# A change to a kernel

A Trainium2 kernel in raw Bass. Each change is traced through the code before it is run; then its result is given, and at the end why.

## The inputs

The reference program's inputs, by name, type and shape:

~~~text
x: float32 [128, 128, 128]
adj: int32 [128, 128, 128]
nodemask: float32 [128, 128]
L0_gnn_W: float32 [128, 128]
L0_gnn_a: float32 [32]
L1_gnn_W: float32 [128, 128]
L1_gnn_a: float32 [256, 1]
L2_gnn_W_fwd: float32 [128, 128]
L2_gnn_W_bwd: float32 [128, 128]
L2_gnn_W_loop: float32 [128, 128]
L2_gnn_Wg_fwd: float32 [128, 128]
L2_gnn_Wg_bwd: float32 [128, 128]
L2_gnn_Wg_loop: float32 [128, 128]
L2_gnn_b_fwd: float32 [39, 128]
L2_gnn_b_bwd: float32 [39, 128]
L2_gnn_b_loop: float32 [1, 128]
L2_gnn_bg_fwd: float32 [39, 128]
L2_gnn_bg_bwd: float32 [39, 128]
L2_gnn_bg_loop: float32 [1, 128]
L3_gnn_Wq: float32 [4, 128, 32]
L3_gnn_Wk: float32 [4, 128, 32]
L3_gnn_Wv: float32 [4, 128, 32]
L3_gnn_Wo: float32 [128, 128]
L3_gnn_bo: float32 [128]
~~~

## The kernel

This version passes the check below. Parts that the changes do not touch are left out, as marked.

~~~python
import math
import concourse.bass as bass
from concourse import mybir
from contextlib import ExitStack
F32 = mybir.dt.float32
BF16 = mybir.dt.bfloat16
I32 = mybir.dt.int32
ALU = mybir.AluOpType
ACT = mybir.ActivationFunctionType
AX_X = mybir.AxisListType.X
B = 128
N = 128
D = 128
EPS = 1e-5
NG = 4
T = B // NG
RING = 4
BANK = 512
LOOP0, LOOP1 = 2, 30
def need(eng, sem, value):
    if isinstance(value, int) and value <= 0:
        return
    eng.wait_ge(sem, value)
# ... lines 24 to 54 left out
class Rows:
    def __init__(self, nc, sb, sem, L, stats, cut, half):
        self.nc, self.stats, self.cut, self.half, self.logs = nc, stats, cut, half, 0
        self.mean, self.rstd, self.nmr, self.d, self.v = (sb(f"{n}{L}", [N, B], F32) for n in ("mean", "rstd", "nmr", "dev", "var"))
        self.link, self.var, self.log, self.root, self.negate, self.done = (sem(f"rows{L}_{n}") for n in "link var log root negate done".split())
    def columns(self, portion):
        return slice(0, self.cut) if portion == 0 else slice(self.cut, B)
    def variance(self, dve, portion):
# ... lines 63 to 65 left out
        nc.vector.tensor_tensor(mean, me, mo, ALU.add).then_inc(self.link, 1)
        nc.vector.tensor_tensor(d, me, mo, ALU.subtract).then_inc(self.link, 1)
        nc.vector.tensor_tensor(v, ve, vo, ALU.add).then_inc(self.link, 1)
# ... lines 69 to 71 left out
        nc.vector.tensor_scalar(v, v, 1.0 / D, EPS, ALU.mult, ALU.add).then_inc(self.link, 1)
        dve.wait_ge(self.link, 8 * portion + 5)
        nc.vector.tensor_tensor(v, v, d, ALU.add).then_inc(self.var, 1)
    def roots(self, act, portion):
        nc, c = self.nc, self.columns(portion)
        self.logs += 1
        act.wait_ge(self.var, portion + 1)
        nc.scalar.activation(self.rstd[:, c], self.v[:, c], ACT.Ln).then_inc(self.log, 1)
        act.wait_ge(self.log, self.logs)
        nc.scalar.activation(self.rstd[:, c], self.rstd[:, c], ACT.Exp, scale=-0.5).then_inc(self.root, 1)
    def power(self, pool, portion):
        nc, c = self.nc, self.columns(portion)
        pool.wait_ge(self.var, portion + 1)
        nc.gpsimd.tensor_tensor(self.rstd[:, c], self.v[:, c], self.half[:, :].to_broadcast([N, c.stop - c.start]), ALU.pow).then_inc(self.root, 1)
    def refine_pool(self, pool, portion):
        nc, c = self.nc, self.columns(portion)
        r, d, v, mean = self.rstd[:, c], self.d[:, c], self.v[:, c], self.mean[:, c]
        pool.wait_ge(self.root, portion + 1)
# ... lines 90 to 93 left out
        nc.gpsimd.tensor_scalar(d, d, -0.5, 1.5, ALU.mult, ALU.add).then_inc(self.link, 1)
# ... lines 95 to 100 left out
    def refine(self, dve, portion):
        nc, c = self.nc, self.columns(portion)
        r, d, v = self.rstd[:, c], self.d[:, c], self.v[:, c]
        dve.wait_ge(self.root, portion + 1)
# ... lines 105 to 108 left out
        nc.vector.scalar_tensor_tensor(r, d, 1.5, r, ALU.add, ALU.mult).then_inc(self.link, 1)
        dve.wait_ge(self.link, 8 * portion + 8)
        nc.vector.scalar_tensor_tensor(self.nmr[:, c], self.mean[:, c], -1.0, r, ALU.mult, ALU.mult).then_inc(self.done, 1)
def constants(nc, sb, sem, pb, c, k):
# ... lines 113 to 136 left out
    block = Programs()
    block.made, block.ready1, block.ready2, block.ready3 = s["bydve"], made["ready1"], made["folded"], made["sane"]
# ... lines 139 to 150 left out
    def _(act):
        act.dma_start(k["ident"][:, :], c["ident"]).then_inc(s["loadedi"], 16)
# ... lines 153 to 199 left out
    def bounds(act):
# ... lines 201 to 203 left out
        act.wait_ge(s["byact"], made["log"])
        nc.scalar.activation(k["ebound"][:, :], k["ebound"][:, :], ACT.Exp, scale=0.5).then_inc(s["byact"], 1)
    def shifts(dve):
        dve.wait_ge(s["byact"], made["root"])
# ... lines 208 to 240 left out
    def excess(dve):
        dve.wait_ge(s["byact"], made["sized"])
        nc.vector.tensor_scalar(k["excess"][:, :], size[:, :], 1.01 * D * 32.0 ** -0.5, -50.0, ALU.mult, ALU.add).then_inc(s["bydve"], 1)
# ... lines 244 to 249 left out
    block.loads, block.loads_cast = loads, loads_cast
    block.products, block.scales, block.copies, block.norms, block.folds, block.folded, block.bounds, block.shifts = products, scales, copies, norms, folds, folded, bounds, shifts
    block.grams, block.blocks, block.product, block.keep, block.square = grams, blocks, product, keep, square
    block.lengths, block.total, block.sizes, block.excess = lengths, total, sizes, excess
    return block
def multi(nc, sb, sem, pb, k, yres, stats, rall, const, after, later, x_ngd, xt_dgn, adjt):
    H, hd, Q = 8, D // 8, 4
    w, we = hd + 1, D + 16
    S = [pb.pair(0), pb.pair(2)]
# ... lines 259 to 261 left out
    xt = sb("xt0", [D, RING, NG, N], F32)
    pp = sb("pp0", [N, NG, H, N], F32)
    xr = sb("x0", [N, RING, NG, D], F32)
    adj = sb("adj0", [N, RING, NG, N], I32)
# ... lines 266 to 283 left out
    xt_in, x_in, adj_in = ([sem(f"l0_{n}{r}") for r in range(RING)] for n in ("xt_in", "x_in", "adj_in"))
# ... lines 285 to 287 left out
    block = Programs()
    block.projected, block.rows, block.weighed, block.summed, block.turned, block.attended = s["we"], s["rw"], s["p"], s["ot"], s["tv"], s["q"]
    @block.sync
    def _(sp):
# ... lines 292 to 297 left out
        def load_adj(n, slot):
            need(sp, s["p"], NG * (n - 3))
            sp.dma_start(adj[:, slot, :, :], adjt[:, bass.ds(n * NG, NG), :]).then_inc(adj_in[slot], 16)
# ... lines 301 to 322 left out
    def _(pool):
# ... lines 324 to 350 left out
        def values(n, slot):
            need(pool, s["b"], n + 1)
            y = yv[:, slot % 2].rearrange("p (g h) c -> p g h c", g=NG)
            nc.gpsimd.tensor_tensor(y[:, :, :, 0:hd], wh[:, slot, :, 0:D].rearrange("p g (h d) -> p g h d", d=hd),
                                    y[:, :, :, hd:w].to_broadcast([N, NG, H, hd]), ALU.mult).then_inc(s["y"], 1)
# ... lines 356 to 360 left out
        def residual(n, slot, lap):
            need(pool, s["o"], n + 1)
            need(pool, x_in[slot], 16 * (lap + 1))
            nc.gpsimd.tensor_tensor(yres[:, bass.ds(n * NG, NG), :], oo[:, slot % 2].rearrange("p (g d) -> p g d", g=NG), xr[:, slot],
                                    ALU.add).then_inc(s["y_out"], 1)
        nc.gpsimd.memset(one[:, :], 1.0)
        nc.gpsimd.memset(parts[:, :, :], 0.0).then_inc(s["set"], 1)
# ... lines 368 to 374 left out
        def step(t, slot, lap):
            a1, a2, c0 = (slot + 1) % RING, (slot + 2) % RING, (slot - 1) % RING
# ... lines 377 to 397 left out
        block.tail = tail
    @block.scalar
    def _(act):
        def copy_we(n, half, slot, at=we_ps):
            need(act, s["we"], 2 * n + half + 1)
            need(act, s["y"], n - 3)
            nc.scalar.copy(wh[:, slot, 2 * half:2 * half + 2, :], at).then_inc(s["cp"], 1)
        def copy_shift(n, slot, at=b_col):
# ... lines 406 to 452 left out
        def step(t, slot, lap):
            a1, a3, c0 = (slot + 1) % RING, (slot + 3) % RING, (slot - 1) % RING
# ... lines 455 to 495 left out
    def _(dve):
# ... lines 497 to 500 left out
        def top_all(n, slot, at=b_zero):
# ... lines 502 to 513 left out
        def invert(n, slot):
            need(dve, s["tv"], 2 * n + 2)
            nc.vector.reciprocal(rall[:, bass.ds(n, 1), :], turned[:, slot % 2].rearrange("p (o r w) -> p o r w", o=1, w=32)[:, :, :, hd]).then_inc(s["rec"], 1)
# ... lines 517 to 526 left out
        nc.vector.memset(WE[:, :], 0.0).then_inc(s["set"], 1)
# ... lines 528 to 569 left out
        block.last = last
    @block.tensor
    def _(pe):
        def hidden(n, half, slot, lap, first=False):
# ... lines 574 to 585 left out
        def top_row(n, slot, at=b_row):
# ... lines 587 to 590 left out
            nc.tensor.matmul(at, top[:, slot % 2:slot % 2 + 1], k["identb"][:, :], start=True, stop=True,
                             skip_group_check=True).then_inc(s["br"], 1)
        def top_column(n, slot, at=b_col):
            need(pe, s["t1"], n + 1)
            nc.tensor.matmul(at, top1[0:1, slot % 2:slot % 2 + 1].to_broadcast([1, N]), shares[:, :], start=True, stop=True,
                             skip_group_check=True).then_inc(s["bc"], 1)
# ... lines 597 to 603 left out
        def scores(n, g, slot):
            need(pe, s["rw"], 2 * n + g // 2 + 1)
            need(pe, s["p"], NG * n + g - 1)
            for q in range(Q):
                for half in range(2):
                    at = slice(32 * (2 * (g % 2) + half), 32 * (2 * (g % 2) + half) + 32)
                    c = half * BANK + q * N
                    ins = nc.tensor.matmul(S[g % 2][:, c:c + N], rows[at, slot % 2, g // 2, (1 + q) * N:(2 + q) * N], rows[at, slot % 2, g // 2, 0:N],
                                           start=True, stop=True, skip_group_check=True)
            ins.then_inc(s["s"], 1)
        def attend(n, g, slot):
# ... lines 615 to 619 left out
            for half in range(2):
                c = (2 * (g % 2) + half) * N
                for h in range(4):
                    ins = nc.tensor.matmul(O[32 * h:32 * h + w, c:c + N], yv[:, slot % 2, g * H + 4 * half + h, :], pp[:, g, 4 * half + h, :],
                                           start=True, stop=True, skip_group_check=True)
            ins.then_inc(s["q"], 1)
        def turn(n, a):
            need(pe, s["ot"], 2 * n + a + 1)
            need(pe, s["tv"], 2 * n + a)
            for c in range(4):
                ins = nc.tensor.transpose(X[:, c * N:(c + 1) * N], ot[:, a, c * N:(c + 1) * N], k["ident"][:, :])
            ins.then_inc(s["tr"], 1)
        pe.wait_ge(s["set"], 2)
# ... lines 633 to 651 left out
        def step(t, slot, lap):
            a1, a3, c0 = (slot + 1) % RING, (slot + 3) % RING, (slot - 1) % RING
# ... lines 654 to 660 left out
            if in1:
                tiles(t + 1, 0, a1)
            if in3:
                top_row(t + 3, a3)
            if known(t) and t == T - 1:
                pe.wait_ge(s["rw"], 2 * T)
                later.transpose_x(0, 0)
# ... lines 668 to 675 left out
            if in1:
                scores(t + 1, 0, a1)
            attend(t, 2, slot)
            if known(t) and t == T - 1:
                pe.wait_ge(const.made, const.ready1)
                later.expand(0, 0)
            if in1:
                tiles(t + 1, 1, a1)
            if in4:
                hidden(t + 4, 1, slot, lap + 1)
            if in1:
                scores(t + 1, 1, a1)
# ... lines 688 to 693 left out
        later.transpose_x(1, 1)
        turn(T - 1, 1)
    return block
def single(nc, sb, sem, pb, k, yres, stats, const, before, after, rec, layer0, block, later, adjt):
    w, R8 = D + 1, 8
    XT, AB = pb[7], [pb[6], pb[2]]
    WE, Q = (pb.pair(b).rearrange("p (g f) -> p g f", g=NG)[:, :, 0:w] for b in (0, 4))
    adj = sb("adj1", [N, R8, NG, N], BF16)
    xr = sb("x1", [N, R8, NG, D], F32)
    xt = sb("xt1", [D, 2, NG * N], F32)
    cc = sb("cc1", [N, 2, NG], F32)
    yv = sb("yv1", [N, 2, NG, w], F32)
    pp = sb("pp1", [N, 2, NG * N], F32)
    oo = sb("oo1", [N, 2, NG * D], F32)
    ee = sb("ee1", [N, 2, NG * D], F32)
    s = {n: sem(f"l1_{n}") for n in "ln xt_tr xt ab a we bc y p q rec o e z y_out stats".split()}
    adj_in = [sem(f"l1_adj_in{r}") for r in range(R8)]
# ... lines 711 to 713 left out
    block.evacuated, block.weighed, block.valued, block.divided = s["xt"], s["p"], s["y"], s["o"]
    @block.gpsimd
    def _(pool):
        def load_adj(n, slot):
            need(pool, s["p"], n - 3)
            pool.dma_start(adj[:, slot, :, :], adjt[:, bass.ds(n * NG, NG), :]).then_inc(adj_in[slot], 16)
        def residual(n, slot):
            need(pool, s["z"], n + 1)
            nc.gpsimd.tensor_tensor(yres[:, bass.ds(n * NG, NG), :], oo[:, slot % 2].rearrange("p (g d) -> p g d", g=NG), xr[:, slot],
                                    ALU.add).then_inc(s["y_out"], 1)
# ... lines 724 to 727 left out
        block.load_first = load_first
# ... lines 729 to 736 left out
        block.tail = lambda: residual(T - 1, (T - 1) % R8)
        return rest
    @block.scalar
    def _(act):
        def normalize(n, slot, first=0, last=NG):
# ... lines 742 to 748 left out
            if last == NG:
                ins.then_inc(s["ln"], 1)
        def evac_xt(n, slot):
            need(act, s["xt_tr"], n + 1)
# ... lines 753 to 766 left out
        block.normalize, block.evac_xt, block.column_exp, block.row_exp = normalize, evac_xt, column_exp, row_exp
        def step(t, slot, lap):
# ... lines 769 to 772 left out
            if not known(t) or t + 4 < T:
                normalize(t + 4, (slot + 4) % R8, 0, 2)
            if not known(t) or t + 2 < T:
                column_exp(t + 2, (slot + 2) % R8)
            if not known(t) or t + 4 < T:
                normalize(t + 4, (slot + 4) % R8, 2, NG)
# ... lines 779 to 786 left out
            if known(t) and t == T - 3:
                const.lengths(act)
                later.normalize_half(0, 0)
            if known(t) and t == T - 2:
                const.sizes(act)
                later.normalize_half(1, 1)
                nc.scalar.preload_act_table_set("exp_and_others")
                later.evac_xt(0, 0)
            if known(t) and t == T - 1:
                later.evac_xt(1, 1)
                later.normalize_half(2, 2)
        def rest():
            normalize(2, 2, 0, 2)
            column_exp(1, 1)
            normalize(2, 2, 2)
            row_exp(1, 1)
            normalize(3, 3)
            steps(act, step, end, R8)
            elu(T - 1, (T - 1) % R8)
            later.tanh(0, 0)
        return rest
    @block.vector
    def _(dve):
        def values(n, slot):
            need(dve, s["bc"], n + 1)
            y = yv[:, slot % 2]
            nc.vector.scalar_tensor_tensor(y[:, :, 0:D], WE[:, :, 0:D], 1.0, y[:, :, D:w].to_broadcast([N, NG, D]),
                                           ALU.add, ALU.mult).then_inc(s["y"], 1)
        def weights(n, slot, lap):
            need(dve, s["a"], n + 1)
            need(dve, adj_in[slot], 16 * (lap + 1))
            need(dve, s["q"], n - 1)
            for g in range(NG):
                ins = nc.vector.scalar_tensor_tensor(pp[:, slot % 2, g * N:(g + 1) * N], AB[slot % 2][:, g * N:(g + 1) * N],
                                                     cc[:, slot % 2, g:g + 1], adj[:, slot, g, :], ALU.max, ALU.mult)
            ins.then_inc(s["p"], 1)
        def denominators(n, slot):
            need(dve, s["q"], n + 1)
            nc.vector.reciprocal(rec[:, bass.ds(n, 1), :], Q[:, :, D].rearrange("p (o g) -> p o g", o=1)).then_inc(s["rec"], 1)
        def divide(n, slot):
            need(dve, s["rec"], n + 1)
            need(dve, s["y_out"], n - 1)
            nc.vector.tensor_tensor(oo[:, slot % 2, :].rearrange("p (g d) -> p g d", d=D), Q[:, :, 0:D],
                                    rec[:, bass.ds(n, 1), :].rearrange("p o g -> p g o").to_broadcast([N, NG, D]),
# ... lines 831 to 841 left out
        block.values = values
# ... lines 843 to 845 left out
        block.weights = weights_first
        def step(t, slot, lap):
# ... lines 848 to 862 left out
            if known(t) and t >= T - 2:
                later.normalize(t - T + 3, t - T + 3)
            denominators(t, slot)
# ... lines 866 to 872 left out
            if known(t) and t == T - 3:
                later.normalize(0, 0)
# ... lines 875 to 882 left out
        block.last = last
        return rest
    @block.tensor
    def _(pe):
        def transpose_x(n, slot):
            need(pe, s["ln"], n + 1)
            need(pe, s["xt"], n)
            for g in range(NG):
                ins = nc.tensor.transpose(XT[:, g * N:(g + 1) * N], xr[:, slot, g, :], k["ident"][:, :])
            ins.then_inc(s["xt_tr"], 1)
        def expand(n, slot):
# ... lines 894 to 896 left out
            for g in range(NG):
                ins = nc.tensor.matmul(WE[:, g, :], xt[:, slot % 2, g * N:(g + 1) * N], k["w1e"][:, :], start=True, stop=True,
                                       skip_group_check=True)
# ... lines 900 to 902 left out
        def attend(n, slot):
# ... lines 904 to 906 left out
            for g in range(NG):
                ins = nc.tensor.matmul(Q[:, g, :], pp[:, slot % 2, g * N:(g + 1) * N], yv[:, slot % 2, g, :],
                                       start=True, stop=True, skip_group_check=True)
# ... lines 910 to 913 left out
        block.transpose_x, block.expand = transpose_x, expand_first
        def step(t, slot, lap):
            if known(t) and t == T - 1:
                later.hidden(0, 0)
                pe.wait_ge(s["p"], T)
                later.transpose_x(1, 1)
# ... lines 920 to 931 left out
            if known(t) and t == T - 2:
                const.total(pe)
                later.transpose_x(0, 0, XT)
# ... lines 935 to 941 left out
def relational(nc, sb, sem, pb, k, yres, stats, const, before, after, adjbad, layer1, block, later, adj_mgn):
# ... lines 943 to 945 left out
    xt = sb("xt2", [D, 2, NG, N], F32)
    adj = sb("adj2", [N, RING, NG, N], F32)
    th = sb("th2", [N, 2, NG, D], F32)
    vv = sb("vv2", [N, 2, NG, D], F32)
    sq = sb("sq2", [N, NG * N], BF16)
    s = {n: sem(f"l2_{n}") for n in "ln ln2 xt_tr xt hg tanh v o y_out check stats".split()}
    adj_in = [sem(f"l2_adj_in{r}") for r in range(RING)]
    block.evacuated, block.valued, block.finished = s["xt"], s["v"], s["y_out"]
    @block.gpsimd
    def _(pool):
        def load_adj(n, slot):
            need(pool, s["o"], n - 3)
            need(pool, s["check"], n - 3)
            pool.dma_start(adj[:, slot % RING, :, :], adj_mgn[:, bass.ds(n * NG, NG), :]).then_inc(adj_in[slot % RING], 16)
# ... lines 960 to 973 left out
    def _(act):
# ... lines 975 to 982 left out
        def evac_xt(n, slot):
            at = pb[7] if known(n) and n == 0 else PT
            need(act, s["xt_tr"], n + 1)
            need(act, s["hg"], n - 1)
            nc.scalar.activation(xt[:, slot % 2].rearrange("p g n -> p (g n)"), at[:, :], ACT.Identity, bias=k["ident"][:, D - 1:D],
# ... lines 988 to 993 left out
        def check(n, slot, lap):
            need(act, adj_in[slot % RING], 16 * (2 * lap + slot // RING + 1))
            need(act, s["check"], n)
            nc.scalar.activation(sq[:, :], adj[:, slot % RING].rearrange("p g n -> p (g n)"), ACT.Square, bias=k["minushalf"][:, :],
                                 accum_out=adjbad[:, bass.ds(n, 1)]).then_inc(s["check"], 1)
        block.normalize_half, block.evac_xt, block.tanh = normalize_half, evac_xt, tanh
        def step(t, slot, lap):
            a0, a1 = (slot + 2) % R8, (slot + 1) % R8
# ... lines 1002 to 1005 left out
            if not known(t) or t + 1 < T:
                tanh(t + 1, a1)
            if known(t) and t == T - 2:
                nc.scalar.preload_act_table_set("natural_log_exp_and_others")
                later.evac_xt(0, 0)
            check(t, slot, lap)
            if known(t) and t == T - 1:
                later.evac_q(0, 0)
# ... lines 1014 to 1019 left out
    def _(dve):
        def normalize(n, slot):
# ... lines 1022 to 1027 left out
            ins.then_inc(s["ln"], 1)
        def values(n, slot):
# ... lines 1030 to 1032 left out
            nc.vector.scalar_tensor_tensor(vv[:, slot % 2], th[:, slot % 2], 1.0, h, ALU.add, ALU.mult).then_inc(s["v"], 1)
        def finish(n, slot):
            need(dve, s["o"], n + 1)
            nc.vector.scalar_tensor_tensor(yres[:, bass.ds(n * NG, NG), :], O[slot % 2].rearrange("p (g d) -> p g d", g=NG), 0.0,
                                           xr[:, slot, :, :], ALU.max, ALU.add).then_inc(s["y_out"], 1)
# ... lines 1038 to 1044 left out
        block.normalize = normalize
        def step(t, slot, lap):
# ... lines 1047 to 1049 left out
            if known(t) and t == T - 4:
                after.refine(dve, 0)
            if not known(t) or t >= 1:
                finish(t - 1, (slot - 1) % R8)
            if not known(t) or t + 3 < T:
                normalize(t + 3, (slot + 3) % R8)
            if not known(t) or t + 1 < T:
                values(t + 1, (slot + 1) % R8)
            if known(t) and t >= T - 3:
# ... lines 1059 to 1065 stand in the diff
                layer1.last()
                const.excess(dve)
            if known(t) and t == 4:
                before.refine(dve, 1)
            if known(t) and t == 8:
                later.set_tiles()
        def rest():
            values(0, 0)
            steps(dve, step, 26, R8, 10)
# ... lines 1075 to 1080 left out
        block.last, block.variance = last, variance
        return rest
    @block.tensor
    def _(pe):
        def transpose_x(n, slot, at=PT):
            need(pe, s["ln"], n + 1)
            need(pe, s["ln2"], n + 1)
            need(pe, s["xt"], n)
            for g in range(NG):
                ins = nc.tensor.transpose(at[:, g * N:(g + 1) * N], xr[:, slot, g, :], k["ident"][:, :])
            ins.then_inc(s["xt_tr"], 1)
        def hidden(n, slot):
            need(pe, s["xt"], n + 1)
            need(pe, s["v"], n - 1)
            for g in range(NG):
                out = HG[slot % 2][:, g * 2 * D:(g + 1) * 2 * D]
                ins = nc.tensor.matmul(out, xt[:, slot % 2, g, :], k["w2b"][:, :], start=True, stop=True, skip_group_check=True)
            ins.then_inc(s["hg"], 1)
        def gather(n, slot, lap):
            need(pe, adj_in[slot % RING], 16 * (2 * lap + slot // RING + 1))
            need(pe, s["v"], n + 1)
            need(pe, s["y_out"], n - 1)
            for g in range(NG):
                ins = nc.tensor.matmul(O[slot % 2][:, g * D:(g + 1) * D], adj[:, slot % RING, g, :], vv[:, slot % 2, g, :], start=True, stop=True,
                                       skip_group_check=True)
# ... lines 1106 to 1110 left out
        block.transpose_x, block.hidden = transpose_x, hidden_first
        def step(t, slot, lap):
# ... lines 1113 to 1116 left out
            if known(t) and t == T - 2:
                pe.wait_ge(s["xt"], T)
                later.transpose_x(0, 0)
            if known(t) and t == T - 1:
                later.queries(0, 0)
                later.keys(0, 0)
                later.transpose_x(1, 1)
# ... lines 1124 to 1127 left out
        return rest
def heads(nc, sb, sem, pb, k, yres, stats, const, before, rsum, layer2, block, end, adjt, out_ngd):
    H, E = 4, 32
    SCALE = E ** -0.5
    S = [pb[3], pb[6], pb[4], pb[5]]
    XV, QO, KD, WF = pb[2], pb[0], pb[1], pb[7]
    pp = sb("pp3", [N, 2, H, NG * N], F32)
    qt = sb("qt3", [D, 2, NG * N], F32)
    kt = sb("kt3", [D, 2, NG * N], F32)
# ... lines 1137 to 1144 stand in the diff
    va = sb("va3", [N, 2, NG * D], F32)
    both = sb("both3", [N, 2, NG, 2], F32)
    apart = sb("apart3", [N, 2, NG], F32)
    var = sb("var3", [N, 2, NG], F32)
    inv = sb("inv3", [N, 2, NG], F32)
    eps = sb("eps3", [N, 1], F32)
    out_done = sem("l3_out_done")
# ... lines 1152 to 1158 stand in the diff
    def _(sp):
        def store(n):
            sp.wait_ge(s["out"], n + 1)
            sp.dma_start(out_ngd[:, bass.ds(n * NG, NG), :], yres[:, bass.ds(n * NG, NG), :]).then_inc(out_done, 16)
        with sp.Fori(0, T) as n:
            store(n)
        sp.wait_ge(out_done, 16 * T)
# ... lines 1166 to 1176 stand in the diff
            need(pool, s["ln"], n + 1)
            need(pool, s["y_out"], n - 1)
            nc.gpsimd.tensor_tensor(xb[:, slot % 2], xr[:, slot], k["bo"][:, :].rearrange("p (o d) -> p o d", o=1).to_broadcast([N, NG, D]),
                                    ALU.add).then_inc(s["xb"], 1)
# ... lines 1181 to 1188 stand in the diff
            load_adj(1, 1)
            steps(pool, step, 26)
        return rest
    @block.scalar
    def _(act):
        def evac_xt(n, slot):
            need(act, s["xt_tr"], n + 1)
            need(act, s["v"], n - 1)
            nc.scalar.copy(xt[:, slot % 2, :], XV[:, :]).then_inc(s["xt"], 1)
        def evac_q(n, slot):
            need(act, s["q"], n + 1)
            need(act, s["s"], n - 1)
            nc.scalar.copy(qt[:, slot % 2, :], QO[:, :]).then_inc(s["qt"], 1)
        def evac_v(n, slot):
            need(act, s["v"], n + 1)
            need(act, s["o"], n - 1)
            nc.scalar.copy(va[:, slot % 2, :], XV[:, :]).then_inc(s["va"], 1)
        def exps(n, h, slot):
            if h == 0:
                need(act, s["s"], n + 1)
                need(act, s["den"], n - 1)
            nc.scalar.activation(pp[:, slot % 2, h], S[h][:, :], ACT.Exp, bias=k["nobound"][:, :],
                                 scale=SCALE).then_inc(s["p"], 1)
        def reciprocals(n, slot):
            need(act, s["den"], n + 1)
            need(act, s["rec"], n)
            nc.scalar.activation(lden[:, :], KD[:, :], ACT.Ln, scale=rise[:, :]).then_inc(s["log"], 1)
            need(act, s["log"], n + 1)
            need(act, s["on"], n - 1)
            nc.scalar.activation(rec[:, slot % 2, :], lden[:, :], ACT.Exp, scale=-1.0, bias=k["excess"][:, :],
                                 accum_out=rsum[:, bass.ds(n, 1)]).then_inc(s["rec"], 1)
        def roots(n, slot):
            need(act, s["var"], n + 1)
            nc.scalar.activation(var[:, slot % 2], var[:, slot % 2], ACT.Ln, bias=eps[:, :], scale=1.0 / D).then_inc(s["lvar"], 1)
            need(act, s["lvar"], n + 1)
            nc.scalar.activation(inv[:, slot % 2], var[:, slot % 2], ACT.Exp, scale=-0.5).then_inc(s["root"], 1)
        block.evac_xt, block.evac_q = evac_xt, evac_q
# ... lines 1226 to 1243 left out
        def rest():
            evac_xt(1, 1)
            act.wait_ge(const.made, const.ready3)
            nc.scalar.activation(rise[:, :], k["excess"][:, :], ACT.Exp).then_inc(s["rise"], 1)
            evac_v(0, 0)
            act.wait_ge(s["set"], 1)
            act.wait_ge(s["rise"], 1)
# ... lines 1251 to 1254 left out
    def _(dve):
        def normalize(n, slot):
            need(dve, s["xb"], n - 3)
            need(dve, s["xt_tr"], n - 3)
            if known(n):
                dve.wait_ge(before.done, 1)
            for g in range(NG):
                at = n * NG + g
                ins = nc.vector.tensor_scalar(xr[:, slot, g, :], yres[:, bass.ds(at, 1), :].rearrange("p o d -> p (o d)"),
                                              before.mean[:, bass.ds(at, 1)], before.rstd[:, bass.ds(at, 1)], ALU.subtract, ALU.mult)
            ins.then_inc(s["ln"], 1)
        def evac_k(n, slot):
# ... lines 1267 to 1276 stand in the diff
            need(dve, s["w"], n - 1)
            nc.vector.tensor_tensor(on[:, slot % 2, :], QO[:, :], rec[:, slot % 2, :], ALU.mult).then_inc(s["on"], 1)
        def finish(n, slot):
            need(dve, s["w"], n + 1)
            need(dve, s["xb"], n + 1)
            nc.vector.tensor_tensor(yres[:, bass.ds(n * NG, NG), :], WF[:, :].rearrange("p (g d) -> p g d", g=NG),
                                    xb[:, slot % 2], ALU.add).then_inc(s["y_out"], 1)
        def statistics(n, slot):
            need(dve, s["y_out"], n + 1)
# ... lines 1286 to 1290 left out
        def moments(n, slot):
            need(dve, s["link"], 3 * n + 1)
            st = stats[:, bass.ds(n * NG, NG), :]
            a, b, v = both[:, slot % 2], apart[:, slot % 2], var[:, slot % 2]
            nc.vector.tensor_tensor(b, st[:, :, 1], st[:, :, 4], ALU.subtract).then_inc(s["link"], 1)
            nc.vector.tensor_tensor(a, st[:, :, 1:3], st[:, :, 4:6], ALU.add).then_inc(s["link"], 1)
            need(dve, s["link"], 3 * n + 3)
            nc.vector.scalar_tensor_tensor(b, b, D / 4.0, b, ALU.mult, ALU.mult).then_inc(s["sq"], 1)
            nc.vector.tensor_scalar(a[:, :, 0], a[:, :, 0], 0.5, None, ALU.mult).then_inc(s["half"], 1)
            need(dve, s["sq"], n + 1)
            nc.vector.tensor_tensor(v, a[:, :, 1], b, ALU.add).then_inc(s["var"], 1)
        def result(n, slot):
            need(dve, s["root"], n + 1)
            need(dve, s["half"], n + 1)
            for g in range(NG):
                y = yres[:, bass.ds(n * NG + g, 1), :].rearrange("p o d -> p (o d)")
# ... lines 1307 to 1316 stand in the diff
            in3 = not known(t) or t + 3 < T
            inc = not known(t) or t >= 1
# ... lines 1319 to 1329 stand in the diff
                normalize(t + 3, a3)
            if not known(t) or t >= 2:
                result(t - 2, (slot - 2) % RING)
            if known(t) and t == 0:
                layer2.variance()
            if known(t) and t == 1:
                before.refine(dve, 1)
            if known(t) and t == T - 5:
                end.first(dve)
# ... lines 1339 to 1351 left out
    def _(pe):
        def transpose_x(n, slot):
            need(pe, s["ln"], n + 1)
            need(pe, s["xt"], n)
            need(pe, s["va"], n - 1)
            for g in range(NG):
                ins = nc.tensor.transpose(XV[:, g * N:(g + 1) * N], xr[:, slot, g, :], k["ident"][:, :])
            ins.then_inc(s["xt_tr"], 1)
        def queries(n, slot):
            need(pe, s["xt"], n + 1)
            need(pe, s["on"], n - 1)
            nc.tensor.matmul(QO[:, :], k["w3q"][:, :], xt[:, slot % 2, :], start=True, stop=True).then_inc(s["q"], 1)
        def keys(n, slot):
            need(pe, s["xt"], n + 1)
            need(pe, s["log"], n - 1)
            nc.tensor.matmul(KD[:, :], k["w3k"][:, :], xt[:, slot % 2, :], start=True, stop=True).then_inc(s["kk"], 1)
        def vals(n, slot):
            need(pe, s["xt"], min(n + 2, T) if known(n) else n + 2)
            for g in range(NG):
                ins = nc.tensor.matmul(XV[:, g * D:(g + 1) * D], xt[:, slot % 2, g * N:(g + 1) * N], k["w3v"][:, :],
# ... lines 1372 to 1394 stand in the diff
                for h in range(H):
                    ins = nc.tensor.matmul(QO[h * E:(h + 1) * E, g * N:(g + 1) * N], va[:, slot % 2, g * D + h * E:g * D + (h + 1) * E],
# ... lines 1397 to 1402 stand in the diff
                                       skip_group_check=True)
            ins.then_inc(s["den"], 1)
        def project(n, slot):
            need(pe, s["on"], n + 1)
            need(pe, s["y_out"], n)
            for g in range(NG):
                ins = nc.tensor.matmul(WF[:, g * D:(g + 1) * D], on[:, slot % 2, g * N:(g + 1) * N], k["w3ot"][:, :],
                                       start=True, stop=True)
            ins.then_inc(s["w"], 1)
# ... lines 1412 to 1414 left out
        block.transpose_x, block.queries, block.keys = transpose_x, queries_first, keys
        def step(t, slot, lap):
            a1, a2, c0 = (slot + 1) % RING, (slot + 2) % RING, (slot - 1) % RING
            in1 = not known(t) or t + 1 < T
            in2 = not known(t) or t + 2 < T
            inc = not known(t) or t >= 1
            scores(t, slot)
            if in2:
                transpose_x(t + 2, a2)
            if in1:
                keys(t + 1, a1)
            if inc:
                project(t - 1, c0)
# ... lines 1428 to 1435 stand in the diff
            pe.wait_ge(layer2.finished, T)
            steps(pe, step, 26)
            project(T - 1, (T - 1) % RING)
        return rest
class General:
    def __init__(self, nc, sb, pb, k, c, out_ngd):
        self.nc, self.pb, self.k, self.c, self.out = nc, pb, k, c, out_ngd
        self.adji = sb("g_adji", [N, N], I32)
        self.adjti = sb("g_adjti", [N, N], I32)
# ... lines 1445 to 1447 left out
        self.xt = sb("g_xt", [D, N], F32)
        self.y = sb("g_y", [N, D], F32)
        self.mask = sb("g_mask", [N, N], F32)
        self.fill = sb("g_fill", [N, N], F32)
        self.wh = sb("g_wh", [N, D], F32)
        self.qt = sb("g_qt", [D, N], F32)
        self.kt = sb("g_kt", [D, N], F32)
# ... lines 1455 to 1510 left out
    def dve_edges(self, dve, op, value):
        nc = self.nc
        self.link(nc.vector.tensor_scalar(self.mask[:, :], self.adjf[:, :], value, None, op))
        self.link(nc.vector.tensor_scalar(self.fill[:, :], self.mask[:, :], -1.0, 3e38, ALU.add, ALU.mult))
    def dve_softmax(self, dve, scores, slope, scale):
# ... lines 1516 to 1519 left out
        self.link(nc.vector.tensor_tensor(e[:, :], e[:, :], self.mask[:, :], ALU.mult))
        self.link(nc.vector.tensor_tensor(e[:, :], e[:, :], self.fill[:, :], ALU.add))
        self.link(nc.vector.reduce_max(sm[:, 0:1], e[:, :], AX_X))
        self.by_act(nc.vector.tensor_scalar(e[:, :], e[:, :], sm[:, 0:1], None, ALU.subtract))
        self.link(nc.vector.tensor_tensor(e2[:, :], e2[:, :], self.mask[:, :], ALU.mult))
# ... lines 1525 to 1528 left out
    def dve_norm(self, dve):
# ... lines 1530 to 1532 left out
        self.by_act(nc.vector.tensor_scalar(bn[:, 6:7], self.small[:, 1:2], EPS, None, ALU.add))
# ... lines 1534 to 1543 left out
    def pe_softmax(self, pe, values, out):
        nc = self.nc
        self.pe_take(pe)
        self.pe_give(nc.tensor.transpose(self.pb[2][:, 0:N], self.e2[:, :], self.k["ident"][:, :]))
        self.pe_take(pe)
        self.pe_give(nc.tensor.matmul(out, self.pt[:, :], values, start=True, stop=True))
    def pe_transpose(self, pe, src):
        self.pe_take(pe)
        self.pe_give(self.nc.tensor.transpose(self.pb[0][:, 0:N], src[:, :], self.k["ident"][:, :]))
# ... lines 1553 to 1561 left out
    def front(self, nc, tsb, sem, g):
# ... lines 1563 to 1566 left out
        with nc.Block() as block:
            @block.sync
            def _(sp):
                for dst, src in ((self.adji, c["adj"]), (self.adjti, c["adjt"]), (self.x, c["x"]), (self.xt, c["xt"])):
                    sp.dma_start(dst[:, :], src[:, bass.ds(g, 1), :].rearrange("p o n -> p (o n)")).then_inc(self.loaded, 16)
            @block.vector
            def _(dve):
# ... lines 1574 to 1577 left out
                for H, hd, at, _ in layers:
                    if H == 1:
# ... lines 1580 to 1582 left out
                    for h in range(H):
# ... lines 1584 to 1586 left out
                    self.link(nc.vector.tensor_copy(self.y[:, (H - 1) * hd:H * hd], pb[3][:, 0:hd]))
                    if H == 1:
                        self.by_act(nc.vector.tensor_scalar(self.e[:, :], self.y[:, :], 0.0, None, ALU.min))
                        self.link(nc.vector.scalar_tensor_tensor(self.y[:, :], self.y[:, :], 0.0, self.e2[:, :], ALU.max, ALU.add))
                        self.link(nc.vector.scalar_tensor_tensor(self.y[:, :], self.y[:, :], -1.0, self.x[:, :], ALU.add, ALU.add))
                    else:
                        self.link(nc.vector.tensor_tensor(self.y[:, :], self.y[:, :], self.x[:, :], ALU.add))
# ... lines 1594 to 1598 left out
                self.by_pe(nc.vector.scalar_tensor_tensor(self.val[:, 1, 0:D], self.e[:, :], 1.0, self.val[:, 0, 0:D],
                                                          ALU.add, ALU.mult))
            @block.scalar
            def _(act):
                for H, hd, at, _ in layers:
                    for h in range(H):
                        self.act_softmax(act)
                    if H == 1:
# ... lines 1607 to 1611 left out
            def _(pe):
                for H, hd, at, wm in layers:
                    self.pe_take(pe)
                    self.pe_give(nc.tensor.matmul(pb[1][:, 0:D], self.xt[:, :], wm[:, :], start=True, stop=True))
                    for h in range(H):
                        self.pe_take(pe)
                        nc.tensor.matmul(pb[0][:, 0:N], self.xt[:, :], self.wide[:, at + h, :], start=True, stop=False)
                        self.pe_give(nc.tensor.matmul(pb[0][:, 0:N], self.wide[:, at + H + h, :], self.xt[:, :], start=False, stop=True))
# ... lines 1620 to 1622 left out
                nc.tensor.matmul(pb[3][:, 0:2 * D], k["onesf"][0:1, :], k["brow"][0:1, 0:2 * D], start=True, stop=False, skip_group_check=True)
                nc.tensor.matmul(pb[3][:, 0:2 * D], self.xt[:, :], k["w2"][:, :], start=False, stop=True, skip_group_check=True)
# ... lines 1625 to 1627 left out
                self.pe_give(nc.tensor.matmul(pb[4][:, 0:D], self.onehot[:, 0, :], self.val[:, 1, 0:D], start=True, stop=False,
                                              skip_group_check=True))
    def relation(self, nc, tsb, sem, r):
        pb = self.pb
        self.sems(sem, "relation")
        with nc.Block() as block:
            @block.vector
            def _(dve):
# ... lines 1636 to 1638 left out
                self.by_act(nc.vector.tensor_tensor(self.val[:, :, :], self.hg[:, :, :], pb[5][:, :].rearrange("p (e d) -> p e d", e=2), ALU.add))
                self.link(nc.vector.tensor_scalar(self.val[:, :, D:2 * D], self.val[:, :, D:2 * D], 0.5, 0.5, ALU.mult, ALU.add))
# ... lines 1641 to 1647 left out
            def _(pe):
# ... lines 1649 to 1651 left out
                for e in range(2):
                    nc.tensor.matmul(pb[4][:, 0:D], self.onehot[:, e, :], self.val[:, e, 0:D], start=False, stop=False,
                                     skip_group_check=True)
    def back(self, nc, tsb, sem, g):
# ... lines 1656 to 1658 left out
        H, E = 4, 32
        with nc.Block() as block:
            @block.vector
            def _(dve):
                self.link(nc.vector.tensor_scalar(self.y[:, :], pb[4][:, 0:D], 0.0, None, ALU.max))
                self.link(nc.vector.tensor_tensor(self.y[:, :], self.y[:, :], self.x[:, :], ALU.add))
# ... lines 1665 to 1667 left out
                nc.vector.tensor_copy(self.qt[:, :], pb[1][:, 0:N])
                nc.vector.tensor_copy(self.kt[:, :], pb[1][:, N:2 * N])
                for h in range(H):
# ... lines 1671 to 1673 left out
                self.by_pe(nc.vector.tensor_copy(self.y[:, (H - 1) * E:H * E], pb[3][:, 0:E]))
                self.by_pe(nc.vector.tensor_copy(self.xt[:, :], pb[0][:, 0:N]))
                self.link(nc.vector.tensor_tensor(self.y[:, :], pb[3][:, 0:D], self.x[:, :], ALU.add))
                self.dve_norm(dve)
            @block.scalar
            def _(act):
                self.act_norm(act)
                for h in range(H):
# ... lines 1682 to 1684 left out
            def _(pe):
# ... lines 1686 to 1690 left out
                for h in range(H):
                    r = slice(h * E, (h + 1) * E)
                    self.pe_take(pe)
                    self.pe_give(nc.tensor.matmul(pb[0][:, 0:N], self.qt[r, :], self.kt[r, :], start=True, stop=True))
# ... lines 1695 to 1697 left out
                nc.tensor.matmul(pb[3][:, 0:D], k["onesf"][0:1, :], k["brow"][0:1, 2 * D:], start=True, stop=False, skip_group_check=True)
                self.pe_give(nc.tensor.matmul(pb[3][:, 0:D], self.xt[:, :], k["w3ot"][:, :], start=False, stop=True, skip_group_check=True))
                self.pe_transpose(pe, self.x)
            @block.sync
            def _(sp):
                sp.wait_ge(self.operands, 3 * H + 5)
                sp.dma_start(self.out[:, bass.ds(g, 1), :].rearrange("p o d -> p (o d)"), self.x[:, :]).then_inc(self.stored, 16)
                sp.wait_ge(self.stored, 16)
def verdict(nc, sb, sem, pb, k, rec, adjbad, rsum, rall, flag):
# ... lines 1707 to 1709 left out
    block = Programs()
    def first(dve):
        nc.vector.reduce_max(col[:, 0:1], rec[:, :, :].rearrange("p a g -> p (a g)"), AX_X).then_inc(s["own"], 1)
# ... lines 1713 to 1739 left out
    block.first, block.combine, block.decide = first, combine, decide
# ... lines 1741 to 1745 left out
def layers(nc, sb, sem, fast, pb, k, c, yres, stats, rall, rec1, adjbad, rsum, flag, out_ngd):
# ... lines 1747 to 1758 left out
    relational(nc, place2, sem, pb, k, yres, stats, const, r1, r2, adjbad, l1, l2, l3, c["adj"])
# ... lines 1760 to 1808 left out
        def sb(name, shape, dt):
            return ctx.enter_context(nc.sbuf_tensor(name, shape, dt))
# ... lines 1811 to 1820 left out
            def sem(name):
                sems.append(nc.alloc_semaphore(name=name))
                return sems[-1]
# ... lines 1824 to 1841 left out
def kernel(**inputs):
# ... lines 1843 to 1846 left out
    lay = {
        "x": i["x"].transpose(1, 0, 2),
        "xt": i["x"].transpose(2, 0, 1),
        "adj": i["adj"].transpose(1, 0, 2),
        "adjt": i["adj"].transpose(2, 0, 1),
        "w0": i["L0_gnn_W"], "w0t": i["L0_gnn_W"].T,
        "a0": np.concatenate([i["L0_gnn_a"].reshape(2, 16).T] * 8, axis=0),
        "w1": i["L1_gnn_W"], "w1t": i["L1_gnn_W"].T, "a1": i["L1_gnn_a"].reshape(2, D).T,
# ... lines 1855 to 1862 left out
        "ident": np.eye(N, dtype=np.float32),
# ... lines 1864 to 1878 left out
~~~

## The check

Each version is built for the chip and then run in the instruction-level simulator with its race detector on. The run must end, and the outputs must be finite and agree with the reference within bounds. A version can fail by a data race, a semaphore race, a deadlock, NaN or inf, wrong values, a read of memory that it has not written, or a refusal by the build. The simulator fills memory that was never written with NaN and refuses most reads of bytes that still belong to an earlier tile.

## Change 1, to the kernel above

~~~diff
--- before.py
+++ after.py
@@ -1059,7 +1059,6 @@
                 later.normalize(t - T + 3, t - T + 3)
             if known(t) and t == T - 1:
                 later.evac_k(0, 0)
-                later.invert(0, 0, 0)
             if not known(t) or t >= 1:
                 statistics(t - 1, (slot - 1) % R8)
             if known(t) and t == 0:
@@ -1137,8 +1136,6 @@
     xr = sb("x3", [N, RING, NG, D], F32)
     xt = sb("xt3", [D, 2, NG * N], F32)
     adj = sb("adj3", [N, RING, NG * N], BF16)
-    nota = sb("nota3", [N, 2, NG * N], BF16)
-    far = sb("far3", [N, N], BF16)
     onesh = sb("onesh3", [N, E], F32)
     rise = sb("rise3", [N, 1], F32)
     xb = sb("xb3", [N, 2, NG, D], F32)
@@ -1152,7 +1149,7 @@
     lden = sb("lden3", [D, NG * N], F32)
     rec = sb("rec3", [D, 2, NG * N], F32)
     on = sb("on3", [D, 2, NG * N], F32)
-    s = {n: sem(f"l3_{n}") for n in ("set ln xt_tr xt q qt kk kt v va rise pm nota xb link sq half var lvar root out s p o den log rec on "
+    s = {n: sem(f"l3_{n}") for n in ("vm set ln xt_tr xt q qt kk kt v va rise pm xb link sq half var lvar root out s p o den log rec on "
                                      "w y_out").split()}
     adj_in = [sem(f"l3_adj_in{r}") for r in range(RING)]
     @block.sync
@@ -1166,11 +1163,13 @@
     @block.gpsimd
     def _(pool):
         def load_adj(n, slot):
-            need(pool, s["nota"], n - 3)
             need(pool, s["pm"], 2 * (n - 3))
+            need(pool, s["vm"], 2 * (n - 3))
             pool.dma_start(adj[:, slot, :].rearrange("p (g n) -> p g n", g=NG),
                            adjt[:, bass.ds(n * NG, NG), :]).then_inc(adj_in[slot], 16)
-        def mask(n, h, slot):
+        def mask(n, h, slot, lap):
+            if h == 0:
+                need(pool, adj_in[slot], 16 * (lap + 1))
             need(pool, s["p"], H * n + h + 1)
             nc.gpsimd.tensor_tensor(pp[:, slot % 2, h], pp[:, slot % 2, h], adj[:, slot], ALU.mult).then_inc(s["pm"], 1)
         def biased(n, slot):
@@ -1181,8 +1180,8 @@
         def step(t, slot, lap):
             if not known(t) or t + 2 < T:
                 load_adj(t + 2, (slot + 2) % RING)
-            mask(t, 0, slot)
-            mask(t, 1, slot)
+            mask(t, 0, slot, lap)
+            mask(t, 1, slot, lap)
             biased(t, slot)
         def rest():
             load_adj(0, 0)
@@ -1267,10 +1266,11 @@
             need(dve, s["kk"], n + 1)
             need(dve, s["s"], n - 1)
             nc.vector.tensor_copy(kt[:, slot % 2, :], KD[:, :]).then_inc(s["kt"], 1)
-        def invert(n, slot, lap):
-            need(dve, adj_in[slot], 16 * (lap + 1))
-            need(dve, s["s"], n - 1)
-            nc.vector.tensor_scalar(nota[:, slot % 2, :], adj[:, slot, :], -1.0, 1.0, ALU.mult, ALU.add).then_inc(s["nota"], 1)
+        def mask(n, h, slot, lap):
+            if h == 2:
+                need(dve, adj_in[slot], 16 * (lap + 1))
+            need(dve, s["p"], H * n + h + 1)
+            nc.vector.tensor_tensor(pp[:, slot % 2, h], pp[:, slot % 2, h], adj[:, slot], ALU.mult).then_inc(s["vm"], 1)
         def divide(n, slot):
             need(dve, s["o"], n + 1)
             need(dve, s["rec"], n + 1)
@@ -1307,10 +1307,9 @@
                 ins = nc.vector.tensor_scalar(y, y, both[:, slot % 2, g, 0:1], inv[:, slot % 2, g:g + 1], ALU.subtract, ALU.mult)
             ins.then_inc(s["out"], 1)
         def set_tiles():
-            nc.vector.tensor_scalar(far[:, :], k["ident"][:, :], -2.0 ** 100, None, ALU.mult)
             nc.vector.memset(eps[:, :], EPS)
             nc.vector.memset(onesh[:, :], 1.0).then_inc(s["set"], 1)
-        block.set_tiles, block.normalize, block.evac_k, block.invert = set_tiles, normalize, evac_k, invert
+        block.set_tiles, block.normalize, block.evac_k = set_tiles, normalize, evac_k
         def step(t, slot, lap):
             a1, a3, c0 = (slot + 1) % RING, (slot + 3) % RING, (slot - 1) % RING
             in1 = not known(t) or t + 1 < T
@@ -1319,11 +1318,12 @@
             if inc:
                 divide(t - 1, c0)
             if in1:
-                invert(t + 1, a1, lap + (slot + 1) // RING)
-            if in1:
                 evac_k(t + 1, a1)
+            mask(t, 2, slot, lap)
             if inc:
                 finish(t - 1, c0)
+            mask(t, 3, slot, lap)
+            if inc:
                 statistics(t - 1, c0)
                 moments(t - 1, c0)
             if in3:
@@ -1372,23 +1372,17 @@
                                        start=True, stop=True)
             ins.then_inc(s["v"], 1)
         def scores(n, slot):
-            need(pe, s["nota"], n + 1)
-            need(pe, s["p"], H * (n - 1) + 2)
-            for h in range(2, H):
-                need(pe, s["p"], H * (n - 1) + h + 1)
-                nc.tensor.matmul(S[h][:, :], far[:, :], nota[:, slot % 2, :], start=True, stop=False, skip_group_check=True)
+            need(pe, s["p"], H * n)
             need(pe, s["qt"], n + 1)
             need(pe, s["kt"], n + 1)
             for g in range(NG):
                 c = slice(g * N, (g + 1) * N)
                 for h in range(H):
                     r = slice(h * E, (h + 1) * E)
-                    ins = nc.tensor.matmul(S[h][:, c], kt[r, slot % 2, c], qt[r, slot % 2, c], start=(h < 2), stop=(h < 2 or g == NG - 1),
+                    ins = nc.tensor.matmul(S[h][:, c], kt[r, slot % 2, c], qt[r, slot % 2, c], start=True, stop=True,
                                            skip_group_check=True)
             ins.then_inc(s["s"], 1)
         def attend(n, slot):
-            need(pe, s["p"], H * (n + 1))
-            need(pe, s["pm"], 2 * (n + 1))
             need(pe, s["va"], n + 1)
             need(pe, s["qt"], min(n + 2, T) if known(n) else n + 2)
             for g in range(NG):
@@ -1397,6 +1391,9 @@
                                            pp[:, slot % 2, h, g * N:(g + 1) * N], start=True, stop=True, skip_group_check=True)
             ins.then_inc(s["o"], 1)
         def denominators(n, slot):
+            need(pe, s["p"], H * (n + 1))
+            need(pe, s["pm"], 2 * (n + 1))
+            need(pe, s["vm"], 2 * (n + 1))
             need(pe, s["kt"], min(n + 2, T) if known(n) else n + 2)
             for h in range(H):
                 ins = nc.tensor.matmul(KD[h * E:(h + 1) * E, :], onesh[:, :], pp[:, slot % 2, h, :], start=True, stop=True,
@@ -1428,8 +1425,8 @@
             if in1:
                 queries(t + 1, a1)
                 vals(t + 1, a1)
+            denominators(t, slot)
             attend(t, slot)
-            denominators(t, slot)
         def rest():
             vals(0, 0)
             pe.wait_ge(s["set"], 1)
~~~

### Trace

1. The diff, in order.
- Layer 2 DVE step, T-1: `later.invert(0, 0, 0)` goes.
- `heads` tiles: `nota3` (2 x 512 bf16, 2048 B) and `far3` (256 B) go.
- Semaphores: `nota` goes and `vm` comes, so the count is equal.
- Pool `load_adj`: the `nota` wait becomes a `vm` wait.
- Pool `mask`: gains `lap` and an `adj_in` wait at h 0.
- DVE: `invert` is replaced by `mask`, used for heads 2 and 3.
- `set_tiles`: drops the `far` write.
- DVE step: `divide`, `evac_k`, `mask 2`, `finish`, `mask 3`, `statistics`, `moments`.
- PE `scores`: the far/nota matmuls go, and every matmul has `start=True, stop=True`.
- PE: `p`/`pm` waits move from `attend` to `denominators`, with `vm` added, and `denominators` now precedes `attend`.

2. Names. Do readers of `nota`, `far` or `invert` remain? The printed uses in `scores`, `load_adj`, `set_tiles`, layer 2 and the exported attributes are all removed. `vm` is in the dictionary string. `onesh` and `eps` are still written by `set_tiles`, whose last memset increments `set`; PE and ACT wait for it.

3. Operands of the DVE mask. `pp[:, slot % 2, h]` is [128, 512] fp32 and `adj[:, slot]` is [128, 512] bf16, both in SBUF from partition 0, with the output in place. This is an ordinary two-input multiply, the same form as the Pool one. Both inputs start in one quadrant, so the different-quadrant hang in the Trainium skill's VectorE page does not arise.

4. Adjacency arrival. The old Pool mask leaned on `nota` through `scores`. Now Pool has `need(pool, adj_in[slot], 16 * (lap + 1))` at h 0 and DVE has the same at h 2. Block 0: slot 0, lap 0, value 16. Block 5: slot 1, lap 1, value 32. Block 31: slot 3, lap 7, value 128. Each slot receives 8 loads, and 8 x 16 = 128. Heads 1 and 3 follow the wait on their own queue.

5. Adjacency reuse. Step t loads block t+2 into the slot of t-2. It waits `pm >= 2(t-1)` and `vm >= 2(t-1)`. For t=2, block 4 waits for 2 and 2, which are both masks of block 0 on each engine. For t=29, block 31 waits for 56 and 56, the masks through block 27. Could two loads fill one semaphore together? No: the earlier block's waits were passed before its masks completed.

6. The values of `p`. Exps of block n, in head order, give 4n+1 to 4n+4. Head 2 waits 4n+3 and head 3 waits 4n+4. The ACT step itself is left out; the old `scores` wait for `H * (n - 1) + h + 1` before overwriting `S[h]` shows that order for heads 2 and 3. The count matches the bytes.

7. Score banks. `need(pe, s["p"], H * n)`: block 0 needs none, block 1 needs 4, block 31 needs 124. All four S banks of the preceding block have then been read. With `start=True` on four column groups per bank, do cleared bits lose sums? Each group is one matmul on its own columns; clearing affects bits, not data. Head h uses row tile h and only bank `S[h]`, so two row tiles never share a bank. Nothing depends on the removed accumulation.

8. `pp` reuse after the swap. `exps` waits `den >= n-1`, the denominators of n-2. That increment now precedes `attend(n-2)`, which still reads the same slot. Can exp overwrite it early? `exps` also has `need(act, s["s"], n + 1)`. On PE, `scores(n)` is issued after `attend(n-2)`. The Trainium skill's TensorE page states that MATMULs start and complete in program order. For block 2, `s >= 3` therefore covers `attend(0)`. The overwrite is held off.

9. Masked values before PE reads. `denominators(n)` waits p 4(n+1), pm 2(n+1), vm 2(n+1). For n=0: 4, 2, 2. For n=31: 128, 64, 64. `attend` follows on PE after those passed waits, so its removed waits are covered. `onesh` is covered by the `set` wait in `rest`.

10. KD and QO. `keys(t+1)` writes KD after `log >= t`; `evac_k` copies it; `denominators(t)` waits `kt >= t+2`, or T at the end; Ln waits `den`. QO: `queries(t+1)` waits `on >= t`, and `attend(t)` waits `qt >= t+2`, so evac_q has read it. `divide` waits both `o` and `rec`, so neither completion stands for the other after the swap. The two banks differ, so Ln on KD beside `attend` on QO does not collide.

11. Does a cycle arise from the DVE waiting for `p`? At step t, `divide(t-1)` needs `attend(t-1)` and reciprocals(t-1), whose denominators were in PE step t-1. `evac_k(t+1)` needs `keys(t+1)`, issued before PE's new wait. `mask(t,2)` needs exps(t), from `scores(t)`, which needs kt t+1 from DVE step t-1. `finish(t-1)` needs `project(t-1)`, placed before `denominators(t)`, and biased(t-1) from Pool step t-1. `mask(t,3)` then needs exp 3. `denominators(t)` needs `vm` only after queries and vals. The printed edges have no cycle. For t=31, no keys or queries remain and the masks still release `denominators`.

12. ACT order is the remaining question. `moments(t-1)` now sits behind `mask(t,3)`, so roots(t-1) issued before `exps(t,3)` would lock. `result(t-2)` needs only roots(t-2), whose moments ended in DVE step t-1, so a safe order exists. `layer2.variance()` at t=0 also now follows `mask(0,3)`; the matching roots serve `refine` at t=1. Lines 1226 to 1243 are left out, so neither placement can be verified.

13. Startup and placement. The removed `invert(0,0,0)` took away only a wait for adjacency arrival and for `s`. `load_adj(0,0)` remains unseen in part, but `load_adj(1,1)` and both masks' waits stand. Removing 2304 B lessens space; how later tiles are placed over older layers is in left-out lines and gives no printed overlap.

14. Values. Heads 2 and 3 formerly got exp of a hugely negative number, zero. Now the finite exp is multiplied by 0 or 1, as heads 0 and 1 already are. `exps` has no accumulator output that would sum unmasked terms. The later sum uses masked `pp`.

15. Weighing. No printed access is unordered. The riskiest is exp overwriting `pp` while the later `attend` reads it, closed by `need(act, s["s"], n + 1)` with in-order matmul completion. The residual risk is a lock through the unseen ACT order, then shifted placement. The forecast is a pass.

Verdict before the run: it passes the check (chance of passing: 77 in 100).

### Result

The version passed the check. It also gave the right result on a Trainium2 chip.

## Why change 1 passed

A near version failed with a data race:

~~~text
RaceCondition: Single-core race (core 0)
READ(pp3_82) without proper synchronization with prior op WRITE(pp3_82) which is DVE instruction #1095, but this READ is only synchronized with DVE instructions through #1094.
Prior Instruction I-6056 : DVE TensorTensor wait:S[l3_p]>=3 out=[dt.float32@pp3_82_set+1024:[[4096, 128], [1, 512]]] in=[dt.float32@pp3_82_set+1024:[[4096, 128], [1, 512]], dt.bfloat16@adj3_87_set:[[2048, 128], [1, 512]]] op=AluOpType.mult  update:S[l3_vm]++1
[cut]
~~~

From that version to this one:

~~~diff
--- before.py
+++ after.py
@@ -1384,5 +1384,4 @@
             ins.then_inc(s["s"], 1)
         def attend(n, slot):
-            need(pe, s["vm"], 2 * (n + 1))
             need(pe, s["va"], n + 1)
             need(pe, s["qt"], min(n + 2, T) if known(n) else n + 2)
@@ -1395,4 +1394,5 @@
             need(pe, s["p"], H * (n + 1))
             need(pe, s["pm"], 2 * (n + 1))
+            need(pe, s["vm"], 2 * (n + 1))
             need(pe, s["kt"], min(n + 2, T) if known(n) else n + 2)
             for h in range(H):
~~~

The easiest place to break is the first PE read of the masks' output. In `step`, `denominators(t, slot)` now precedes `attend(t, slot)`. Its matmuls read `pp[:, slot % 2, h, :]` for all four heads, and DVE rewrites heads 2 and 3 in place. The line that keeps this right is `need(pe, s["vm"], 2 * (n + 1))` inside `denominators`. `attend` follows on the same queue, so the passed wait covers it too.

The near version held that line in `attend`, after the first reader. Its message names the write: DVE TensorTensor, wait `S[l3_p]>=3`, output at element offset 1024 = 2 x 512, so slot 0, head 2, block 0, with `update:S[l3_vm]++1`. The message as printed, cut after the prior instruction, does not name the reader; it is likely the head 2 matmul of `denominators(0, 0)`. That matmul had waited for `p` and `pm` but not `vm`, and neither says that DVE has finished.

The deciding rule comes from the message and the code: with no barrier between them, a read of what another engine wrote needs a wait that covers the last write of those bytes, placed before the first reader on that queue.

The reverse hazard, exp refilling a slot that `attend` still reads, is closed by `need(act, s["s"], n + 1)`. `scores(n)` is issued after `attend(n-2)`, and the Trainium skill's TensorE page has MATMULs complete in program order.

The trace in hindsight. Step 9 decided it, with p 4, pm 2, vm 2 for block 0 and 128, 64, 64 for block 31; step 8 closed the reuse.

Step 12 is false in "needs only roots(t-2)": `result` also has `need(dve, s["half"], n + 1)`, met by `moments(t-2)`.

Step 13 is false in "took away only a wait for adjacency arrival and for s": for n = 0 the `s` value is -1, so `need` emits no wait. An instruction and its `nota` increment went as well. Its "`load_adj(0,0)` remains unseen in part" is false too: the diff prints that call in Pool's `rest`, just before `load_adj(1, 1)`.

Steps 6, 12 and 13 rested on left-out lines. The pass settles the ACT order and the placement for this run, and the chip gave the right result.

To carry over. When a change reorders two consumers on one queue and adds a second engine that rewrites their input, check that the wait on each writer's semaphore stands before whichever consumer is now issued first.
